# A change to a kernel

A Trainium2 kernel in raw Bass. Each change is traced through the code before it is run; then its result is given, and at the end why.

## The inputs

The reference program's inputs, by name, type and shape:

~~~text
L0_attn_x: float32 [4, 1024, 128]
L0_attn_wq: float32 [128, 1024]
L0_attn_wk_down: float32 [128, 64]
L0_attn_wv_down: float32 [128, 64]
L0_attn_wk_up: float32 [32, 128]
L0_attn_wv_up: float32 [32, 128]
L0_attn_wo: float32 [1024, 128]
L0_ffn_rhs: float32 [128, 128]
L1_attn_W_KQV: float32 [384, 128]
L1_attn_W_O: float32 [128, 128]
L1_ffn_W1: float32 [512, 128]
L1_ffn_b1: float32 [512]
L1_ffn_W2: float32 [128, 512]
L1_ffn_b2: float32 [128]
~~~

## The kernel

This version passes the check below. Parts that the changes do not touch are left out, as marked.

~~~python
from contextlib import ExitStack
import numpy as np
import concourse.bass as bass
from concourse import mybir
F32 = mybir.dt.float32
BF16 = mybir.dt.bfloat16
ACT = mybir.ActivationFunctionType
ALU = mybir.AluOpType
AX = mybir.AxisListType
P = 128
B, T, D = 4, 1024, 128
TILES = T // P
HALF = TILES // 2
NEG = -1.0e30
LOWEST = -3.0e38
MAGIC = 1.5 * 2.0 ** 23
EPS = 1e-5
H0, HD0, LAT = 8, 128, 32
H1, HD1, FF = 16, 8, 512
HU = 4
UNITS = (2, H1 // HU)
WIDTH = (HU * LAT + 2 * LAT, 3 * HU * HD1)
VW = (64, 32)
VD = (LAT, HD1)
SCALE = (float(HD0) ** -0.5, float(HD1) ** -0.5)
E_STEPS = [(c, i, j) for c in range(2) for i in range(4 * c + 4) for j in range(HU)]
GROUPS = [(c, i) for c in range(2) for i in range(4 * c + 4)]
M_STEPS = [(j, t, h) for j in range(HU) for t in range(TILES) for h in range(1 + t // HALF)]
NE, NM, NG = len(E_STEPS), len(M_STEPS), len(GROUPS)
E_RING, M_RING = 2, 3
SLOTS = (
    {0: ["K0"], 2: ["Q0"], 4: ["K1"], 5: ["X0"], 7: ["X1"], 8: ["Q1"], 9: ["G0"], 11: ["G1"], 12: ["Q2"], 13: ["J0"], 14: ["J1"],
     15: ["Q3"], 16: ["J2"], 17: ["J3"], 25: ["F0"], 27: ["F1"], 31: ["R0"], 33: ["R1"], 46: ["R2"], 47: ["R3"]},
    {0: ["K0"], 2: ["Q0"], 5: ["K1"], 9: ["G0"], 10: ["Q1"], 11: ["X0"], 12: ["X1"], 14: ["J0"], 16: ["J1"],
     25: ["F0"], 31: ["R0"], 47: ["R1"]},
)
SPLIT_SLOTS = ((19, 23, 27, 34), (21, 23, 24, 26))
ROTATE_SLOT = 17
VALUES_SLOT = 8
TAKE_SLOTS = (22, 7)
TAIL = (
    {18: ["A0h0"], 19: ["A1h0"], 20: ["Yh0"], 21: ["A0h1"], 22: ["A1h1"], 23: ["Yh1"],
     32: ["QXh0"], 34: ["FFh0"], 38: ["QXh1"], 40: ["FFh1"]},
    {17: ["Ah0"], 18: ["Zh0"], 20: ["Ah1"], 21: ["Zh1"], 32: ["XTh0"], 34: ["XTh1"],
     36: [f"H{k}h{h}" for h in range(2) for k in range(4)], 41: ["Oh0"], 43: ["Oh1"]},
)
TAIL_PARTS = (
    {21: [("add", 0)], 24: [("add", 1)], 25: [("norm", 0)], 28: [("quantise", 0)], 31: [("norm", 1)], 34: [("quantise", 1)],
     36: [("product", 0)], 41: [("product", 1)], 43: [("out", 0)], 46: [("out", 1)]},
    {19: [("add", 0)], 22: [("add", 1)], 28: [("norm", 0)], 31: [("norm", 1)],
     42: [("product", 0)], 44: [("product", 1)], 47: [("out", 0), ("out", 1)]},
)
NORM_SLOTS = ({21: [0], 24: [1], 36: [2], 41: [3]}, {20: [0], 23: [1], 42: [2], 44: [3]})
SPLIT_COST = (3000, 900)
VECTOR_COPIES = (("K0",), ("K0",))
PV_LAG = 6
def pv_due(s):
    if s - PV_LAG < 2 or 16 <= s - PV_LAG < 18:
        return 0 if s - PV_LAG < 2 else 16
    behind = {8: 2, 9: 4, 24: 18, 25: 20}
    return behind[s] if s in behind else min(NE, s - PV_LAG + 1)
def in_unit(layer, name, u, has1, has2, prev, tail):
    if name in SLOTS_NAMES[layer]:
        kind = name[0]
        if kind in "KQR":
            return has1
        if kind == "X":
            return has2 and u == UNITS[layer] - 2
        if kind == "J":
            return has2
        return prev if kind == "G" else True
    return tail
SLOTS_NAMES = [[x for names in SLOTS[l].values() for x in names] for l in range(2)]
REDO_SECOND = ("R2", "R1")
LAST_REDO = ("R3", "R1")
TAIL_NAMES = [[x for names in TAIL[l].values() for x in names] for l in range(2)]
PE_ROUND = {"Y": 1000, "H": 900, "O": 3600}
PART = {"add": 1900, "norm": 1600, "quantise": 3000, "product": 2600, "out": 1400}
M_FIRST, M_LAST, NEG_LAST = 3, 44, 30
C0, C1 = 400, 900
def spread_maxima(layer, rounds, has2, tail, beside):
    time, other = [], []
    for e, (c, i, j) in enumerate(E_STEPS):
        w = 512 - P * max(0, i - 4 * c)
        time.append(C0 + w * (1.3 if layer == 0 else 0.9) + sum(PE_ROUND.get(x[0], C1) for x in rounds[e]))
        o = sum(700 for x in rounds[e] if x[0] in "FG") + sum(600 * (layer + 1) for x in rounds[e] if x in VECTOR_COPIES[layer])
        o += 1300 // (layer + 1) if e in TAKE_SLOTS else 0
        o += SPLIT_COST[layer] if has2 and e in SPLIT_SLOTS[layer] else 0
        o += sum(PART[x] for x, h in TAIL_PARTS[layer].get(e, [])) if tail else 0
        for ev in beside.get(e, []):
            time[-1] += C1 if ev[0] == "round" else 0
            o += PART[ev[2]] if ev[0] == "part" else 0
        other.append(o)
    cost = [170 + 1.04 * min(512, P * (t + 1) - 512 * h) for j, t, h in M_STEPS]
    span = range(M_FIRST, M_LAST + 1)
    scale = (sum(cost) + sum(other[e] for e in span)) / sum(time[e] for e in span)
    due, left, done = [], 0.0, 0
    for e in range(NE):
        if e in span:
            left += scale * time[e] - other[e]
        while done < NM and e >= M_FIRST and (e >= M_LAST or cost[done] <= left or (e >= NEG_LAST and done < NM // 2)):
            left -= cost[done]
            done += 1
        due.append(done)
    return due
class Unit:
    def __init__(self, layer, b, u, base, has1=True, has2=True, prev=True, tail=False, beside=None):
        self.b, self.u, self.base = b, u, base
        self.n = b * UNITS[layer] + u
        self.par = u % 2
        self.has1, self.has2, self.prev, self.tail = has1, has2, prev, tail
        self.rounds = {}
        for e in range(NE):
            names = SLOTS[layer].get(e, []) + TAIL[layer].get(e, [])
            self.rounds[e] = [x for x in names if in_unit(layer, x, u, has1, has2, prev, tail)]
        self.beside = beside or {}
        self.names = []
        for e in range(NE):
            self.names += self.rounds[e] + [(ev[1], ev[2]) for ev in self.beside.get(e, []) if ev[0] == "round"]
        self.due = spread_maxima(layer, self.rounds, has2, tail, self.beside) + [0]
        self.negmax = (self.due.index(next(d for d in self.due if d >= NM // 2)), M_LAST)
    def at(self, name):
        return self.base + self.names.index(name)
def lead_script(l):
    rounds = lambda kinds, end="": [("round", l, x + end) for k in kinds for x in SLOTS_NAMES[l] if x[0] == k]
    out = [("round", l, "X0"), ("round", l, "X1")] + rounds("J", "u0") + ([("rotate", l, 0)] if l else [])
    out += [("split", l, 0, stage) for stage in range(4)] + rounds("KQ")
    out += [("maxima", l, m, m + 4) for m in range(0, NM, 4)] + [("negmax", l, 0), ("negmax", l, 1)] + rounds("R")
    out += [("values", l)] + rounds("J", "u1") + ([("rotate", l, 1)] if l else [])
    return out + [("split", l, 1, stage) for stage in range(4)]
def close_script(l):
    out = [[("flush", l)], [("take", l)]] + [[("round", l, x)] for x in SLOTS_NAMES[l] if x[0] == "G"]
    for e in range(NE):
        out += [[("part", l, part, h)] for part, h in TAIL_PARTS[l].get(e, []) if part not in ("add", "product")]
        for x in TAIL[l].get(e, []):
            out.append([("round", l, x)])
            if x[0] in "YZFO":
                out[-1].append(("part", l, "add" if x[0] in "YZ" else "product", int(x[-1])))
                out[-1].append(("norm", l, int(x[-1]) + (0 if x[0] in "YZ" else 2)))
    return out
def bridge():
# ... lines 142 to 147 left out
    for m, e in enumerate(at[:NM]):
        early.setdefault(e, []).append(("maxima", 1, m, m + 1))
    between = [("flush", 0), ("take", 0), ("clear", 1, 1)] + rest[:1] + [("round", 0, "G0"), ("round", 0, "G1")] + rest[1:]
    late = {e: group for e, group in zip(CLOSE_SLOTS, close[4:])}
    assert len(close[4:]) == len(CLOSE_SLOTS) and len(at) >= NM
    return early, between, late
LEAD_SLOTS = ((2, "round", ["X0"]), (4, "round", ["X1"]), (6, "round", ["J0u0"]), (8, "round", ["J1u0"]), (11, "rotate", [0]),
              (15, "split", [0]), (19, "round", ["K0"]), (20, "round", ["Q0"]), (21, "round", ["K1"]), (23, "round", ["Q1"]),
              (34, "negmax", [0]), (36, "round", ["R0"]), (38, "values", [0]), (40, "round", ["J0u1"]), (42, "round", ["J1u1"]),
              (46, "negmax", [1]), (47, "round", ["R1"]))
LEAD_MAXIMA = range(22, 46)
CLOSE_SLOTS = (3, 4, 6, 7, 8, 9, 11, 13, 15, 17, 19, 21, 23, 25, 28, 30)
EARLY, BETWEEN, LATE = bridge()
SCRIPTS = (lead_script(0), BETWEEN, [ev for group in close_script(1) for ev in group])
class Plan:
    def __init__(self, layer, start, before=None):
        U = UNITS[layer]
        script = [(ev[1], ev[2]) for ev in SCRIPTS[layer] if ev[0] == "round"]
        base = start + len(script)
        self.before = before
        self.start, self.script = start, script
        self.head = Unit(layer, 0, 0, base, prev=False, beside=LATE if layer == 1 else None)
        base += len(self.head.names)
        self.layer, self.first = layer, base
# ... lines 172 to 175 left out
        for n in range(self.loops * U + 1, B * U):
            self.end.append(Unit(layer, n // U, n % U, base, has1=n + 1 < B * U, has2=n + 2 < B * U, tail=n % U == 0,
                                 beside=EARLY if layer == 0 and n == B * U - 1 else None))
            base += len(self.end[-1].names)
        self.close = base
        self.next_head = None
    def units(self, b):
        out, at = [], 0
        per = 0
        U = UNITS[self.layer]
# ... lines 186 to 194 left out
    def lead_at(self, name):
        key = (self.layer, name)
        if self.before and key in self.before.end[-1].names:
            return self.before.end[-1].at(key)
        return self.start + self.script.index(key)
    def close_at(self, name):
        key = (self.layer, name)
        script = [(ev[1], ev[2]) for ev in SCRIPTS[self.layer + 1] if ev[0] == "round"]
        return self.close + script.index(key) if key in script else self.next_head.at(key)
def two_layers(nc, x_d, wq_d, wkd_d, wvd_d, wku_d, wvu_d, wo_d, rhs_d, wkqv_d, wo1_d, w1_d, b1_d, w2_d, b2_d,
# ... lines 205 to 207 left out
    with ctx:
        def sb(name, shape, dt=F32):
            return ctx.enter_context(nc.sbuf_tensor(name, shape, dt))
        def views(name, size, *tensors):
            whole, out = sb(name, [P, size]), []
            for offset, shape, dt in tensors:
                n = int(np.prod(shape)) // (2 if dt == BF16 else 1)
                assert offset + n <= size
                v = whole[:, offset:offset + n]
                v = v.bitcast(BF16) if dt == BF16 else v
                names = [f"a{k}" for k in range(len(shape))]
                pattern = f"p ({' '.join(names)}) -> p {' '.join(names)}"
                out.append(v.rearrange(pattern, **dict(zip(names, shape))) if len(shape) > 1 else v)
            return out
        def sem(name):
            return ctx.enter_context(nc.semaphore(name))
# ... lines 224 to 263 left out
        KT = sb("KT", [P, 2, 4, T], BF16)
        V = [sb("V0", [P, 2, TILES, VW[0]]), sb("V1", [P, 2, TILES, HU * VW[1]])]
# ... lines 266 to 268 left out
        OT = sb("OT", [P, 2, 2, 512])
# ... lines 270 to 285 left out
        ps_st = [ctx.enter_context(nc.psum_tensor(f"ps_st{i}", [P, 512], F32)) for i in range(E_RING)]
        ps_s = [ctx.enter_context(nc.psum_tensor(f"ps_s{i}", [P, 512], F32)) for i in range(M_RING)]
        ps_acc = [ctx.enter_context(nc.psum_tensor(f"ps_acc{i}", [P, 512], F32)) for i in range(2)]
        pt = ctx.enter_context(nc.psum_tensor("pt", [P, 512], F32))
# ... lines 290 to 297 left out
        S = []
        for l in range(2):
            S.append({n: sem(f"{n}_{l}") for n in (
                "xs_in", "xr_in", "xs_used", "xr_free", "pt_full", "pt_free", "split_done", "rope_done",
                "st_full", "st_free", "masked", "pv_done", "acc_free", "s_full", "s_free",
                "negmax_done", "v_ready", "act_ready", "stats_ready", "rstd_ready", "mid_ready", "x_ready", "out_ready", "out_done0", "out_done1",
                "chain")})
# ... lines 305 to 310 left out
        mid_d = nc.dram_tensor("between_layers", (B, T, D), F32, kind="Internal").ap()
# ... lines 312 to 314 left out
        def chunk_cols(c, i):
            lo = P * max(0, i - 4 * c)
            return lo, 512 - lo
        def key_cols(t, h):
            return 512 * h, min(512, P * (t + 1) - 512 * h)
        def has_diagonal(t, h):
            return h == t // HALF
        def tokens(dram, b):
            if isinstance(b, int):
                return dram[b]
            return dram[bass.ds(b, 1)].rearrange("a p t d -> (a p) t d")
        def hidden_bank(name):
            return pt if int(name[1]) % 2 == 0 else ps_acc[0]
        def slots_out(l, name, par):
            k = int(name[1])
            if name[0] == "K":
                return KT[:, par, k, :]
            if l == 0:
                return QT[:, par, k + (4 if name[0] == "R" else 0), :]
            return QT1[:, par, k + (2 if name[0] == "R" else 0), :]
# ... lines 335 to 353 left out
            def load_tokens(l, b):
                sp.wait_ge(S[l]["xs_used"], b)
                if l == 1:
                    for h in range(2):
                        sp.wait_ge(S[0][f"out_done{h}"], b * 16 + 32)
                sp.dma_start(xs[:, :, :], tokens(x_v if l == 0 else mid_v, b)).then_inc(S[l]["xs_in"], 16)
            def load_residual(l, b):
                sp.wait_ge(S[l]["xr_free"], b + 1)
                sp.dma_start(xr[:, :, :], tokens(x_v if l == 0 else mid_v, b)).then_inc(S[l]["xr_in"], 16)
            def store(l, b):
                for h in range(2):
                    sp.wait_ge(S[l]["out_ready"], b * 2 + h + 1)
                    sp.dma_start(tokens(mid_v if l == 0 else out_v, b)[:, HALF * h:HALF * h + HALF, :], x2[:, h, :, :]).then_inc(S[l][f"out_done{h}"], 16)
# ... lines 367 to 384 left out
        def _(pe):
            layers = []
            def setup(k, need=None):
                if need is not None:
                    pe.wait_ge(setup_mid, need)
                if k:
                    pe.wait_ge(setup_free, k)
# ... lines 392 to 427 left out
            def layer(l):
                s, plan, U = S[l], plans[l], UNITS[l]
                wp = wp0 if l == 0 else wp1
                def transfer(index, fill, banks=1):
                    pe.wait_ge(s["pt_free"], index + 2 - banks)
                    fill().then_inc(s["pt_full"], 1)
                def prep_round(index, name, b, u, n):
                    par = u % 2
                    k = int(name[1])
                    def fill():
                        if name[0] == "X":
                            for t in range(HALF):
                                last = pe.transpose(pt[:, P * t:P * t + P], xs[:, HALF * k + t, :], ident[:, :])
                            return last
                        if name[0] == "J":
                            w, tiles = WIDTH[l], (2 if l == 0 else 4)
                            for t in range(tiles):
                                at = tiles * k + t
                                last = pe.matmul(pt[:, w * t:w * t + w], xT[:, P * at:P * at + P], wp[:, u, :], start=True, stop=True)
                                if at == 0 and u == 0:
                                    last.then_inc(s["xs_used"], 1)
                            return last
                        for t in range(TILES):
                            if l == 0:
                                src = {"K": ka, "Q": qa0, "R": qa1[:, par]}[name[0]][:, t, k, :]
                            else:
                                slots = k_slots if name[0] == "K" else q_slots[:, par]
                                src = slots[:, HU * t + 2 * k:HU * t + 2 * k + 2, :].rearrange("p a n -> p (a n)")
                            last = pe.transpose(pt_b[:, P * t:P * t + P], src, ident_b[:, :])
                        return last
                    if name == "X0":
                        pe.wait_ge(s["xs_in"], b * 16 + 16)
                    if name == "K0":
                        pe.wait_ge(s["split_done"], n + 2)
                    if name[0] == "R" and name in ("R0", REDO_SECOND[l]):
                        pe.wait_ge(s["negmax_done"], n * 2 + (1 if name == "R0" else 2))
                    transfer(index, fill)
                def m_step(m, n, par):
                    j, t, h = M_STEPS[m]
                    k0, w = key_cols(t, h)
                    pe.wait_ge(s["s_free"], n * NM + m + 1)
                    if l == 0:
                        q, k = QT[:, par, j, P * t:P * t + P], KT[:, par, 0, k0:k0 + w]
                    else:
                        q, k = QT1[:, par, j // 2, P * t:P * t + P], KT[:, par, j, k0:k0 + w]
                    pe.matmul(ps_s[m % M_RING][:, 0:w], q, k, start=True, stop=True).then_inc(s["s_full"], 1)
                def e_step(e, n, par):
                    c, i, j = E_STEPS[e]
                    lo, w = chunk_cols(c, i)
                    out = ps_st[e % E_RING][:, 0:w]
                    pe.wait_ge(s["st_free"], n * NE + e + 1)
                    qs = slice(512 * c + lo, 512 * c + 512)
                    ks = slice(P * i, P * i + P)
                    if l == 0:
                        pe.matmul(out, KT[:, par, 0, ks], QT[:, par, j, qs], start=True, stop=False)
                        pe.matmul(out, KT[:, par, 1, ks], QT[:, par, 4 + j, qs], start=False, stop=True).then_inc(s["st_full"], 1)
                    else:
                        pe.matmul(out, KT[:, par, j, ks], QT1[:, par, 2 + j // 2, qs], start=True, stop=True).then_inc(s["st_full"], 1)
                def pv_step(p, n, par):
# ... lines 487 to 489 left out
                    if j == 0:
# ... lines 491 to 496 left out
                        if i == 0:
                            pe.wait_ge(s["acc_free"], n * 2 + c + 1)
                    rows = slice(VW[l] * (j % (P // VW[l])), VW[l] * (j % (P // VW[l])) + VW[l])
                    acc = ps_acc[j // 2] if l == 0 else ps_acc[c]
                    v = V[0][:, par, i, :] if l == 0 else V[1][:, par, i, VW[1] * j:VW[1] * j + VW[1]]
                    last = pe.matmul(acc[rows, lo:512], v, probs[:, g % 3, j, 0:w], start=(i == 0), stop=(i == 4 * c + 3))
                    if j == HU - 1:
                        last.then_inc(s["pv_done"], 1)
                def finish(index, name, n):
                    c, k = (0 if name[0] == "F" else 1), int(name[1])
                    def fill():
                        for t in range(HALF):
                            last = pe.transpose(pt[:, P * t:P * t + P], OT[:, c, k, P * t:P * t + P], ident[:, :])
                        return last
                    pe.wait_ge(s["acc_free"], n * 2 + (c + 1 + (1 if l == 0 else 2)))
                    transfer(index, fill)
                def tail(index, name, b, n):
# ... lines 514 to 516 left out
                    def fill():
# ... lines 518 to 543 left out
                        return last
                    if kind in ("A0", "A") and h == 0:
                        pe.wait_ge(s["act_ready"], b * (2 * U) + 2 * U)
                    if kind == "QX":
# ... lines 548 to 550 left out
                    if name == "H1h0":
                        pe.wait_ge(s["acc_free"], n * 2 + 3)
                    transfer(index, fill, 2 if kind[0] == "H" and name != "H0h0" else 1)
                def one_round(x, index, name):
                    if name[0] in "KQR":
                        prep_round(index, name, x.b, (x.u + 1) % U, x.n + 1)
                    elif name[0] == "X" and name != "XTh0" and name != "XTh1":
                        prep_round(index, name, x.b + 1, 0, x.n + 2)
                    elif name[0] == "J":
                        prep_round(index, name, x.b, (x.u + 2) % U, x.n + 2)
                def unit(x):
                    for e in range(NE):
                        if e == (3 if l == 0 else 2):
                            pe.wait_ge(s["pt_free"], x.base + 1)
                        e_step(e, x.n, x.par)
                        maxima = list(range(x.due[e - 1], x.due[e])) if x.has1 else []
                        for k, name in enumerate(x.rounds[e] + [None]):
                            if name is None:
                                pass
                            elif name in TAIL_NAMES[l]:
                                tail(x.at(name), name, x.b - 1, x.n)
                            elif name[0] in "FG":
                                finish(x.at(name), name, x.n - (name[0] == "G"))
                            else:
                                one_round(x, x.at(name), name)
                            share = len(maxima) if name is None else -(-len(maxima) // (len(x.rounds[e]) + 1 - k))
                            for m in maxima[:share]:
                                if m % (NM // HU) == 0 and (l == 0 or m % (NM // 2) == 0):
                                    q = f"Q{m // (NM // HU)}" if l == 0 else f"Q{m // (NM // 2)}"
                                    pe.wait_ge(s["pt_free"], x.at(q) + 2)
                                m_step(m, x.n + 1, 1 - x.par)
                            maxima = maxima[share:]
                        if x.prev:
                            for p in range(pv_due(NE + e - 1), pv_due(NE + e)):
                                pv_step(p, x.n - 1, 1 - x.par)
                        for p in range(pv_due(e - 1), pv_due(e)):
                            pv_step(p, x.n, x.par)
                        for ev in x.beside.get(e, []):
                            layers[ev[1]][0](ev)
                def perform(ev):
                    if ev[0] == "round":
# ... lines 592 to 598 left out
                        else:
                            if name == "K0" and l == 1:
                                pe.wait_ge(keys_clear, 1)
                            prep_round(plan.lead_at(name), name, 0, 0, 0)
                    elif ev[0] == "maxima":
                        if ev[2] == 0:
                            pe.wait_ge(s["pt_free"], plan.lead_at("Q3" if l == 0 else "Q0") + 2)
                        if l == 1 and ev[2] == NM // 2:
                            pe.wait_ge(s["pt_free"], plan.lead_at("Q1") + 2)
                        for m in range(ev[2], ev[3]):
                            m_step(m, 0, 0)
# ... lines 610 to 629 left out
        def _(act):
            layers = []
            for l in range(2):
                act.sem_inc(S[l]["st_free"], E_RING)
                act.sem_inc(S[l]["v_ready"], 1)
            def layer(l):
                s, plan, U = S[l], plans[l], UNITS[l]
                def copy_out(index, dst, src):
                    act.wait_ge(s["pt_full"], index + 1)
                    act.activation(dst, src, ACT.Copy).then_inc(s["pt_free"], 1)
                def second_keys(name, par):
                    act.activation(KT[64:128, par, 2 * int(name[1]) + 1, :], pt_b[64:128, :], ACT.Copy).then_inc(s["pt_free"], 1)
                def prep_round(index, name, b, u, n, later=False):
                    k = int(name[1])
                    par = u % 2
                    if name[0] == "X":
                        copy_out(index, xT[:, 512 * k:512 * k + 512], pt[:, :])
                    elif name[0] == "J":
                        w, tiles = WIDTH[l], (2 if l == 0 else 4)
                        if k == 0:
                            act.wait_ge(s["split_done"], n + 1)
                            act.wait_ge(s["v_ready"], n + 1)
                        copy_out(index, qkv[:, tiles * k:tiles * k + tiles, 0:w],
                                 pt[:, 0:tiles * w].rearrange("p (t w) -> p t w", w=w))
                    elif name not in VECTOR_COPIES[l]:
                        if name[0] == "K" and l == 1:
                            act.wait_ge(s["pt_full"], index + 1)
                            act.activation(KT[0:64, par, 2 * k, :], pt_b[0:64, :], ACT.Copy)
                            if not later:
                                second_keys(name, par)
                        else:
                            copy_out(index, slots_out(l, name, par), pt_b)
                def e_step(e, n):
                    c, i, j = E_STEPS[e]
                    lo, w = chunk_cols(c, i)
                    g = e // HU
                    if j == 0:
                        act.wait_ge(s["pv_done"], n * NG + g + 1)
                    act.wait_ge(s["st_full"], n * NE + e + 1)
                    act.activation(probs[:, g % 3, j, 0:w], ps_st[e % E_RING][:, 0:w], ACT.Exp, scale=SCALE[l]).then_inc(s["st_free"], 1)
                def tail(index, name, b):
                    h, kind = int(name[-1]), name[:-2]
                    if kind in ("A0", "A1", "A"):
                        k = int(kind[1]) if l == 0 else 0
                        copy_out(index, aT[:, h, k, :], pt[:, :])
                    elif kind == "QX":
                        copy_out(index, qT[:, :], pt_b[:, 0:512])
                    elif kind == "XT":
                        copy_out(index, aT[:, h, 1, :], pt[:, :])
                    elif kind[0] == "H":
                        k = int(kind[1])
                        act.wait_ge(s["pt_full"], index + 1)
                        act.activation(hT[:, h, k, :], hidden_bank(name)[:, :], ACT.Gelu, bias=b1[:, k:k + 1]).then_inc(s["pt_free"], 1)
                def values(n, par, used):
                    if used is not None:
                        act.wait_ge(s["pv_done"], used)
                    if l == 0:
                        act.activation(V[0][:, par, :, 0:LAT], qkv[:, :, HU * LAT + LAT:], ACT.Copy).then_inc(s["v_ready"], 1)
                    else:
                        act.activation(V[1][:, par, :, :].rearrange("p t (j w) -> p t j w", w=VW[1])[:, :, :, 0:HD1],
                                       qkv[:, :, 2 * HU * HD1:3 * HU * HD1].rearrange("p t (j d) -> p t j d", d=HD1),
                                       ACT.Copy).then_inc(s["v_ready"], 1)
                def unit(x):
                    for e in range(NE):
                        if e == VALUES_SLOT and x.has1:
                            values(x.n + 1, 1 - x.par, x.n * NG + 3)
                        e_step(e, x.n)
                        for name in x.rounds[e - 1] if l == 1 and e else []:
                            if name[0] == "K" and name not in VECTOR_COPIES[l]:
                                second_keys(name, 1 - x.par)
                        for name in x.rounds[e]:
                            if name in TAIL_NAMES[l]:
                                tail(x.at(name), name, x.b - 1)
                            elif name[0] in "KQR":
                                prep_round(x.at(name), name, x.b, (x.u + 1) % U, x.n + 1, later=True)
                            elif name[0] in "XJ":
                                prep_round(x.at(name), name, x.b, (x.u + 2) % U, x.n + 2)
                        for ev in x.beside.get(e, []):
                            layers[ev[1]][0](ev)
                def perform(ev):
                    if ev[0] == "round":
                        name = ev[2]
                        if name in TAIL_NAMES[l]:
                            tail(plan.close_at(name), name, B - 1)
                        elif name[0] == "J":
                            prep_round(plan.lead_at(name), name[:2], 0, int(name[3]), int(name[3]))
                        elif name[0] != "G":
                            prep_round(plan.lead_at(name), name, 0, 0, 0)
                    elif ev[0] == "values":
                        act.wait_ge(s["pt_free"], plan.lead_at("J3u0" if l == 0 else "J1u0") + 2)
                        values(0, 0, None)
                return perform, unit
            layers.extend([layer(0), layer(1)])
            for l in range(2):
                for ev in SCRIPTS[l]:
                    layers[ev[1]][0](ev)
                layers[l][1](plans[l].head)
                with act.Fori(0, plans[l].loops) as b:
                    for x in plans[l].units(b):
                        layers[l][1](x)
                for x in plans[l].end:
                    layers[l][1](x)
            for ev in SCRIPTS[2]:
                layers[ev[1]][0](ev)
        @block.gpsimd
        def _(pool):
            layers = []
            steps = [0]
            def then(ins):
                steps[0] += 1
                ins.then_inc(pool_chain, 1)
                pool.wait_ge(pool_chain, steps[0])
            pool.memset(ident[:, :], 0.0)
            pool.memset(ident_b[:, :], 0.0)
            pool.memset(ones[:, :], 1.0)
            pool.memset(minus_half[:, :], -0.5)
            then(pool.memset(causal[:, :], 0.0))
            pool.affine_select(out=ident[:, :], in_=ident[:, :], compare_op=ALU.not_equal, fill=1.0, base=0,
                               pattern=[[-1, P]], channel_multiplier=1)
            pool.affine_select(out=ident_b[:, :], in_=ident_b[:, :], compare_op=ALU.not_equal, fill=1.0, base=0,
                               pattern=[[-1, P]], channel_multiplier=1)
            then(pool.affine_select(out=causal[:, 384:512], in_=causal[:, 384:512], compare_op=ALU.is_ge, fill=NEG,
                                    base=0, pattern=[[-1, P]], channel_multiplier=1))
            pool.memset(qa1[:, :, :, :, :], 0.0)
            pool.memset(ka[:, :, 1, :], 0.0)
# ... lines 755 to 761 left out
            def layer(l):
# ... lines 763 to 780 left out
                def mask(e, n):
                    c, i, j = E_STEPS[e]
                    if i < 4 * c:
                        return
                    pool.wait_ge(s["st_free"], n * NE + (E_RING + e + 1))
                    pool.sem_inc(passed_pool, 1)
                    p = probs[:, (e // HU) % 3, j, 0:P]
                    pool.affine_select(out=p, in_=p, compare_op=ALU.is_ge, fill=0.0, base=0, pattern=[[1, P]],
                                       channel_multiplier=-1).then_inc(s["masked"], 1)
                def norm(k, par):
                    pool.wait_ge(s["stats_ready"], k + 1)
                    pool.sem_inc(passed_pool, 1)
                    pool.tensor_scalar(var[:, par, :], mv[:, par, :, 1], EPS, None, ALU.add).then_inc(s["rstd_ready"], 1)
                    pool.wait_ge(s["rstd_ready"], 2 * k + 1)
                    pool.tensor_tensor(rstd[:, par, :], var[:, par, :], minus_half[:, :], ALU.pow).then_inc(s["rstd_ready"], 1)
                def unit(x):
                    for e in range(NE):
                        mask(e, x.n)
                        if l == 1 and x.has2 and e == ROTATE_SLOT:
                            rotate(x.n + 2, x.at("J1") + 2)
                        for k in NORM_SLOTS[l].get(e, []) if x.tail else []:
                            norm((x.b - 1) * 4 + k, k % 2)
                        for ev in x.beside.get(e, []):
                            layers[ev[1]][0](ev)
                def perform(ev):
                    if ev[0] == "clear":
                        pool.wait_ge(S[0]["st_free"], (B * UNITS[0] - 1 + ev[2]) * NE + E_RING)
                        pool.memset(KT[:, ev[2], :, :], 0.0).then_inc(keys_clear, 1)
                    elif ev[0] == "rotate":
                        rotate(ev[2], plan.lead_at(f"J1u{ev[2]}") + 2)
                    elif ev[0] == "norm":
                        norm((B - 1) * 4 + ev[2], ev[2] % 2)
# ... lines 813 to 826 left out
        def _(dve):
            layers = []
            count = [0]
            def run(chain, ins):
                count[0] += 1
                ins.then_inc(chain, 1)
            def settle(chain):
                dve.wait_ge(chain, count[0])
# ... lines 835 to 839 left out
            def setup_round(k):
                dve.wait_ge(setup_full, k + 1)
# ... lines 842 to 897 left out
            for l in range(2):
                s = S[l]
                dve.sem_inc(s["s_free"], M_RING)
                dve.sem_inc(s["acc_free"], 1 if l == 0 else 2)
                dve.sem_inc(s["split_done"], 1)
                for h in range(2):
                    dve.sem_inc(s[f"out_done{h}"], 16)
                dve.sem_inc(s["xr_free"], 1)
                dve.sem_inc(s["pv_done"], 3)
            def layer(l):
                s, plan, U = S[l], plans[l], UNITS[l]
                chain = s["chain"]
                def copy_out(index, dst, src):
                    dve.wait_ge(s["pt_full"], index + 1)
                    return dve.tensor_copy(dst, src)
# ... lines 913 to 940 left out
                    def put(slots, side, part, ats):
                        for at in ats:
                            last = dve.tensor_copy(slots[:, :, at:at + HD1], part[:, side, :, :])
                        return last
# ... lines 945 to 960 left out
                        put(k_slots, 1, part_m, (8, 24))
                        dve.tensor_tensor(qs[:, :, 40:48], rope[:, 3, 0, :, :], part_m[:, 0, :, :], ALU.subtract)
                        dve.tensor_tensor(k_slots[:, :, 32:40], rope[:, 3, 1, :, :], part_m[:, 1, :, :], ALU.subtract).then_inc(s["split_done"], 1)
                def prep_round(index, name, par):
                    if name in VECTOR_COPIES[l]:
                        k = int(name[1])
                        if l == 0:
                            copy_out(index, slots_out(l, name, par), pt_b).then_inc(s["pt_free"], 1)
                        else:
                            copy_out(index, KT[0:64, par, 2 * k, :], pt_b[0:64, :])
                            dve.tensor_copy(KT[64:128, par, 2 * k + 1, :], pt_b[64:128, :]).then_inc(s["pt_free"], 1)
                def m_step(m, n):
                    j, t, h = M_STEPS[m]
                    k0, w = key_cols(t, h)
                    dve.wait_ge(s["s_full"], n * NM + m + 1)
                    dst, src = mx[:, j, t, h:h + 1], ps_s[m % M_RING][:, 0:w]
                    if has_diagonal(t, h):
                        dve.wait_ge(s["s_free"], n * NM + (m + M_RING - 1))
                        dve.sem_inc(passed_dve, 1)
                        dve.tensor_tensor_reduce(out=scratch[:, m % 2, 0:w], in0=src, in1=causal[:, 512 - w:512], scale=1.0,
                                                 scalar=LOWEST, op0=ALU.add, op1=ALU.max, accum_out=dst).then_inc(s["s_free"], 1)
                    else:
                        dve.reduce_max(dst, src, axis=AX.X).then_inc(s["s_free"], 1)
                def negmax(n, par, half):
                    hs = slice(2 * half, 2 * half + 2)
                    dve.wait_ge(s["s_free"], n * NM + (NM // 2 * (half + 1) + M_RING))
                    a = mt[:, half, :].rearrange("p (j t) -> p j t", j=2)
                    run(chain, dve.tensor_reduce(a, mx[:, hs, :, :], AX.X, ALU.max, negate=True))
                    settle(chain)
                    if l == 0:
                        slot = [qa1[:, par, :, hs, 2 * LAT + k].rearrange("p t j -> p j t") for k in range(2)]
                    else:
                        slot = [q_slots[:, par, :, 48 + k].rearrange("p (t j) -> p j t", j=HU)[:, hs, :] for k in range(2)]
                    run(chain, dve.tensor_copy(slot[0], a))
                    settle(chain)
                    dve.tensor_tensor(slot[1], a, slot[0], ALU.subtract).then_inc(s["negmax_done"], 1)
                def take_acc(c, n):
                    dve.wait_ge(s["pv_done"], n * NG + (3 + 4 + 8 * c))
                    if l == 0:
                        dve.tensor_copy(OT[:, c, 0, :], ps_acc[0][:, :])
                        dve.tensor_copy(OT[:, c, 1, :], ps_acc[1][:, :]).then_inc(s["acc_free"], 1)
                    else:
                        dve.tensor_copy(OT[:, c, 0, :], ps_acc[c][:, :]).then_inc(s["acc_free"], 1)
                def finish(index, name, u):
                    c, k = (0 if name[0] == "F" else 1), int(name[1])
                    nh, w, d = P // VW[l], VW[l], VD[l]
                    o = pt[:, :].rearrange("p (t j w) -> p t j w", t=HALF, w=w)
                    dve.wait_ge(s["pt_full"], index + 1)
                    rs = rsum[:, :, 0:nh]
                    run(chain, dve.reciprocal(rs, o[:, :, :, d]))
                    settle(chain)
                    base = HU * d * u + nh * d * k
                    dst = act_out[:, HALF * c:HALF * c + HALF, base:base + nh * d].rearrange("p t (j d) -> p t j d", d=d)
                    run(chain, dve.tensor_tensor(dst, o[:, :, :, 0:d], rs.unsqueeze(3).to_broadcast([P, HALF, nh, d]), ALU.mult))
                    settle(chain)
                    dve.sem_inc(s["pt_free"], 1)
                    if name[1] == ("1" if l == 0 else "0"):
                        dve.sem_inc(s["act_ready"], 1)
                def statistics(src, k):
                    for t in range(HALF):
                        last = dve.bn_stats(stats[:, t, :], src[:, t, :])
                    run(chain, last)
                    settle(chain)
                    for t in range(HALF):
                        last = dve.bn_aggr(mv[:, k % 2, t, :], stats[:, t, :])
                    last.then_inc(s["stats_ready"], 1)
                def normalise(dst, src, b, k):
                    dve.wait_ge(s["stats_ready"], b * 4 + k + 1)
                    run(chain, dve.tensor_tensor(xm[:, :, :], src, mv[:, k % 2, :, 0].unsqueeze(2).to_broadcast([P, HALF, D]), ALU.subtract))
                    settle(chain)
                    dve.wait_ge(s["rstd_ready"], b * 8 + 2 * k + 2)
                    return dve.tensor_tensor(dst, xm[:, :, :], rstd[:, k % 2, :].unsqueeze(2).to_broadcast([P, HALF, D]), ALU.mult)
                def tail_part(part, h, b, at):
                    bc = lambda v: v.unsqueeze(2).to_broadcast([P, HALF, D])
                    y = pt[:, :].rearrange("p (t d) -> p t d", d=D)
                    if part == "add":
                        dve.wait_ge(s["xr_in"], b * 16 + 16)
                        dve.wait_ge(s["pt_full"], at(f"Yh{h}" if l == 0 else f"Zh{h}") + 1)
                        dve.tensor_tensor(r[:, h, :, :], y, xr[:, HALF * h:HALF * h + HALF, :], ALU.add).then_inc(s["pt_free"], 1)
                        dve.wait_ge(s["pt_free"], at(f"Yh{h}" if l == 0 else f"Zh{h}") + 2)
                        if h == 1:
                            dve.sem_inc(s["xr_free"], 1)
                        statistics(r[:, h, :, :], h)
                    elif part == "norm":
                        done = normalise(x1[:, h, :, :], r[:, h, :, :], b, h)
                        if l == 0:
                            run(chain, done)
                        else:
                            done.then_inc(s["x_ready"], 1)
                            dve.wait_ge(s["x_ready"], b * 2 + h + 1)
                            run(chain, dve.tensor_tensor(x1b[:, h, :, :], x1[:, h, :, :], b2[:, :].unsqueeze(1).to_broadcast([P, HALF, D]), ALU.add))
                        settle(chain)
                    elif part == "quantise":
                        amax, scale, inv = (sl[:, h, k, :] for k in range(3))
                        run(chain, dve.tensor_reduce(amax, x1[:, h, :, :], AX.X, ALU.max, apply_absolute_value=True))
                        settle(chain)
                        run(chain, dve.tensor_scalar(scale, amax, 1e-12, 1.0 / 127.0, ALU.max, ALU.mult))
                        settle(chain)
                        run(chain, dve.reciprocal(inv, scale))
                        settle(chain)
                        run(chain, dve.tensor_tensor(xm[:, :, :], x1[:, h, :, :], bc(inv), ALU.mult))
                        settle(chain)
                        run(chain, dve.tensor_scalar(xm[:, :, :], xm[:, :, :], 127.0, -127.0, ALU.min, ALU.max))
                        settle(chain)
                        dve.tensor_scalar(qb[:, h, :, :], xm[:, :, :], MAGIC, MAGIC, ALU.add, ALU.subtract).then_inc(s["mid_ready"], 1)
                        dve.wait_ge(s["mid_ready"], b * 2 + h + 1)
                    elif part == "product":
                        if l == 0:
                            dve.wait_ge(s["pt_full"], at(f"FFh{h}") + 1)
                            dve.tensor_tensor(r[:, h, :, :], y, bc(sl[:, h, 1, :]), ALU.mult).then_inc(s["pt_free"], 1)
                            dve.wait_ge(s["pt_free"], at(f"FFh{h}") + 2)
                            run(chain, dve.tensor_tensor(r[:, h, :, :], r[:, h, :, :], rsb[:, :].unsqueeze(1).to_broadcast([P, HALF, D]), ALU.mult))
                            settle(chain)
                            run(chain, dve.tensor_tensor(r[:, h, :, :], r[:, h, :, :], x1[:, h, :, :], ALU.add))
                            settle(chain)
                        else:
                            dve.wait_ge(s["pt_full"], at(f"Oh{h}") + 1)
                            dve.tensor_tensor(r[:, h, :, :], y, x1b[:, h, :, :], ALU.add).then_inc(s["pt_free"], 1)
                            dve.wait_ge(s["pt_free"], at(f"Oh{h}") + 2)
                        statistics(r[:, h, :, :], h)
                    else:
                        dve.wait_ge(s[f"out_done{h}"], b * 16 + 16)
                        normalise(x2[:, h, :, :], r[:, h, :, :], b, 2 + h).then_inc(s["out_ready"], 1)
                        dve.wait_ge(s["out_ready"], b * 2 + h + 1)
                split = split0 if l == 0 else split1
                def unit(x):
                    for e in range(NE):
                        if e == TAKE_SLOTS[0]:
                            take_acc(0, x.n)
                        if e == TAKE_SLOTS[1] and x.prev:
                            take_acc(1, x.n - 1)
                        for part, h in TAIL_PARTS[l].get(e, []) if x.tail else []:
                            tail_part(part, h, x.b - 1, x.at)
                        for name in x.rounds[e]:
                            if name in TAIL_NAMES[l]:
                                pass
                            elif name[0] in "KQR":
                                prep_round(x.at(name), name, 1 - x.par)
                            elif name[0] in "FG":
                                finish(x.at(name), name, (x.u - (name[0] == "G")) % U)
                        if x.has2 and e in SPLIT_SLOTS[l]:
                            split(x.n + 2, x.par, SPLIT_SLOTS[l].index(e), x.at("J3" if l == 0 else "J1") + 2)
                        if x.has1:
                            for m in range(x.due[e - 1], x.due[e]):
                                m_step(m, x.n + 1)
                            if e in x.negmax:
                                negmax(x.n + 1, 1 - x.par, x.negmax.index(e))
                        for ev in x.beside.get(e, []):
                            layers[ev[1]][0](ev)
                def perform(ev):
                    if ev[0] == "round":
                        name = ev[2]
                        if name[0] in "KQR" and name not in TAIL_NAMES[l]:
                            prep_round(plan.lead_at(name), name, 0)
                        elif name[0] == "G":
                            finish(plan.close_at(name), name, U - 1)
                    elif ev[0] == "clear" and ev[2] == 0:
                        dve.wait_ge(s["pt_free"], plans[0].end[-1].base + 1)
                        dve.memset(q_slots[:, :, :, :], 0.0)
                        run(chain, dve.memset(k_slots[:, :, :], 0.0))
                        settle(chain)
                        run(chain, dve.memset(k_slots[:, :, 48:50], 1.0))
                        settle(chain)
                    elif ev[0] == "split":
                        split(ev[2], ev[2], ev[3], plan.lead_at(f"J{3 if l == 0 else 1}u{ev[2]}") + 2)
                    elif ev[0] == "maxima":
                        for m in range(ev[2], ev[3]):
                            m_step(m, 0)
                    elif ev[0] == "negmax":
                        negmax(0, 0, ev[2])
                    elif ev[0] == "take":
                        take_acc(1, U * B - 1)
                    elif ev[0] == "part":
                        tail_part(ev[2], ev[3], B - 1, plan.close_at)
                return perform, unit
            layers.extend([layer(0), layer(1)])
            for l in range(2):
                for ev in SCRIPTS[l]:
                    layers[ev[1]][0](ev)
                layers[l][1](plans[l].head)
                settle(S[l]["chain"])
                dve.sem_clear(S[l]["chain"])
                count[0] = 0
                with dve.Fori(0, plans[l].loops) as b:
                    for x in plans[l].units(b):
                        layers[l][1](x)
                    dve.sem_inc(passed_dve, 1)
                    settle(S[l]["chain"])
                    dve.sem_clear(S[l]["chain"])
                    count[0] = 0
                for x in plans[l].end:
                    layers[l][1](x)
            for ev in SCRIPTS[2]:
                layers[ev[1]][0](ev)
_ORDER = ["L0_attn_x", "L0_attn_wq", "L0_attn_wk_down", "L0_attn_wv_down", "L0_attn_wk_up", "L0_attn_wv_up", "L0_attn_wo",
          "L0_ffn_rhs", "L1_attn_W_KQV", "L1_attn_W_O", "L1_ffn_W1", "L1_ffn_b1", "L1_ffn_W2", "L1_ffn_b2"]
def rope_tables():
    inv = (np.float32(1.0) / np.float32(10000.0) ** (np.arange(0, HD1, 2, dtype=np.float32) / np.float32(HD1))).astype(np.float32)
    f = np.arange(T, dtype=np.float32)[:, None] * inv[None, :]
    cos = np.repeat(np.cos(f), 2, axis=1)
    sin = np.stack([-np.sin(f), np.sin(f)], axis=-1).reshape(T, HD1)
    lay = lambda a: np.ascontiguousarray(np.tile(a, (1, 2 * HU)).reshape(TILES, P, 2 * HU * HD1).transpose(1, 0, 2)).astype(np.float32)
    return lay(cos), lay(sin)
def kernel(**inputs):
    import concourse.bacc as _bacc
    from concourse.bass_utils import run_bass_kernel_spmd as _run
    nc = _bacc.Bacc("TRN2", target_bir_lowering=False, num_devices=1)
    arrays, args = {}, []
    for name in _ORDER:
        a = np.ascontiguousarray(inputs[name])
        arrays[f"in_{name}"] = a
        args.append(nc.dram_tensor(f"in_{name}", a.shape, F32, kind="ExternalInput").ap())
    for name, a in zip(("rope_cos", "rope_sin"), rope_tables()):
        arrays[name] = a
        args.append(nc.dram_tensor(name, a.shape, F32, kind="ExternalInput").ap())
    args.append(nc.dram_tensor("out", (B, T, D), F32, kind="ExternalOutput").ap())
# ... lines 1177 to 1180 left out
~~~

## The check

Each version is built for the chip and then run in the instruction-level simulator with its race detector on. The run must end, and the outputs must be finite and agree with the reference within bounds. A version can fail by a data race, a semaphore race, a deadlock, NaN or inf, wrong values, a read of memory that it has not written, or a refusal by the build. The simulator fills memory that was never written with NaN and refuses most reads of bytes that still belong to an earlier tile.

## Change 1, to the kernel above

~~~diff
--- before.py
+++ after.py
@@ -32,7 +32,7 @@
     {0: ["K0"], 2: ["Q0"], 4: ["K1"], 5: ["X0"], 7: ["X1"], 8: ["Q1"], 9: ["G0"], 11: ["G1"], 12: ["Q2"], 13: ["J0"], 14: ["J1"],
      15: ["Q3"], 16: ["J2"], 17: ["J3"], 25: ["F0"], 27: ["F1"], 31: ["R0"], 33: ["R1"], 46: ["R2"], 47: ["R3"]},
     {0: ["K0"], 2: ["Q0"], 5: ["K1"], 9: ["G0"], 10: ["Q1"], 11: ["X0"], 12: ["X1"], 14: ["J0"], 16: ["J1"],
-     25: ["F0"], 31: ["R0"], 47: ["R1"]},
+     25: ["F0"], 31: ["R0"], 46: ["R1"]},
 )
 SPLIT_SLOTS = ((19, 23, 27, 34), (21, 23, 24, 26))
 ROTATE_SLOT = 17
@@ -77,14 +77,13 @@
 PE_ROUND = {"Y": 1000, "H": 900, "O": 3600}
 PART = {"add": 1900, "norm": 1600, "quantise": 3000, "product": 2600, "out": 1400}
 M_FIRST, M_LAST, NEG_LAST = 3, 44, 30
-C0, C1 = 400, 900
+C0, C1 = 800, 900
 def spread_maxima(layer, rounds, has2, tail, beside):
     time, other = [], []
     for e, (c, i, j) in enumerate(E_STEPS):
         w = 512 - P * max(0, i - 4 * c)
         time.append(C0 + w * (1.3 if layer == 0 else 0.9) + sum(PE_ROUND.get(x[0], C1) for x in rounds[e]))
         o = sum(700 for x in rounds[e] if x[0] in "FG") + sum(600 * (layer + 1) for x in rounds[e] if x in VECTOR_COPIES[layer])
-        o += 1300 // (layer + 1) if e in TAKE_SLOTS else 0
         o += SPLIT_COST[layer] if has2 and e in SPLIT_SLOTS[layer] else 0
         o += sum(PART[x] for x, h in TAIL_PARTS[layer].get(e, [])) if tail else 0
         for ev in beside.get(e, []):
@@ -680,6 +679,13 @@
                         k = int(kind[1])
                         act.wait_ge(s["pt_full"], index + 1)
                         act.activation(hT[:, h, k, :], hidden_bank(name)[:, :], ACT.Gelu, bias=b1[:, k:k + 1]).then_inc(s["pt_free"], 1)
+                def take_acc(c, n):
+                    act.wait_ge(s["pv_done"], n * NG + (3 + 4 + 8 * c))
+                    if l == 0:
+                        act.activation(OT[:, c, 0, :], ps_acc[0][:, :], ACT.Copy)
+                        act.activation(OT[:, c, 1, :], ps_acc[1][:, :], ACT.Copy).then_inc(s["acc_free"], 1)
+                    else:
+                        act.activation(OT[:, c, 0, :], ps_acc[c][:, :], ACT.Copy).then_inc(s["acc_free"], 1)
                 def values(n, par, used):
                     if used is not None:
                         act.wait_ge(s["pv_done"], used)
@@ -691,6 +697,10 @@
                                        ACT.Copy).then_inc(s["v_ready"], 1)
                 def unit(x):
                     for e in range(NE):
+                        if e == TAKE_SLOTS[0]:
+                            take_acc(0, x.n)
+                        if e == TAKE_SLOTS[1] and x.prev:
+                            take_acc(1, x.n - 1)
                         if e == VALUES_SLOT and x.has1:
                             values(x.n + 1, 1 - x.par, x.n * NG + 3)
                         e_step(e, x.n)
@@ -715,6 +725,8 @@
                             prep_round(plan.lead_at(name), name[:2], 0, int(name[3]), int(name[3]))
                         elif name[0] != "G":
                             prep_round(plan.lead_at(name), name, 0, 0, 0)
+                    elif ev[0] == "take":
+                        take_acc(1, U * B - 1)
                     elif ev[0] == "values":
                         act.wait_ge(s["pt_free"], plan.lead_at("J3u0" if l == 0 else "J1u0") + 2)
                         values(0, 0, None)
@@ -994,13 +1006,6 @@
                     run(chain, dve.tensor_copy(slot[0], a))
                     settle(chain)
                     dve.tensor_tensor(slot[1], a, slot[0], ALU.subtract).then_inc(s["negmax_done"], 1)
-                def take_acc(c, n):
-                    dve.wait_ge(s["pv_done"], n * NG + (3 + 4 + 8 * c))
-                    if l == 0:
-                        dve.tensor_copy(OT[:, c, 0, :], ps_acc[0][:, :])
-                        dve.tensor_copy(OT[:, c, 1, :], ps_acc[1][:, :]).then_inc(s["acc_free"], 1)
-                    else:
-                        dve.tensor_copy(OT[:, c, 0, :], ps_acc[c][:, :]).then_inc(s["acc_free"], 1)
                 def finish(index, name, u):
                     c, k = (0 if name[0] == "F" else 1), int(name[1])
                     nh, w, d = P // VW[l], VW[l], VD[l]
@@ -1085,10 +1090,6 @@
                 split = split0 if l == 0 else split1
                 def unit(x):
                     for e in range(NE):
-                        if e == TAKE_SLOTS[0]:
-                            take_acc(0, x.n)
-                        if e == TAKE_SLOTS[1] and x.prev:
-                            take_acc(1, x.n - 1)
                         for part, h in TAIL_PARTS[l].get(e, []) if x.tail else []:
                             tail_part(part, h, x.b - 1, x.at)
                         for name in x.rounds[e]:
@@ -1128,8 +1129,6 @@
                             m_step(m, 0)
                     elif ev[0] == "negmax":
                         negmax(0, 0, ev[2])
-                    elif ev[0] == "take":
-                        take_acc(1, U * B - 1)
                     elif ev[0] == "part":
                         tail_part(ev[2], ev[3], B - 1, plan.close_at)
                 return perform, unit
~~~

### Trace

1. Hunks in order.
 - `SLOTS[1]`: round `R1` moves from slot 47 to 46.
 - `C0` goes from 400 to 800, and the `TAKE_SLOTS` term leaves `other` in `spread_maxima`. This alters `due`, the number of maxima steps issued by each slot, on PE and DVE.
 - `take_acc` is added on ACT: reads `ps_acc`, writes `OT`, waits `pv_done`, increments `acc_free`. It is called at slots 22 and 7 and from the "take" event.
 - `take_acc` and its three calls leave DVE.

2. `R1` at slot 46 of layer 1. PE waits `negmax_done` at n*2+2. DVE issues that negmax at `M_LAST` = 44, after maxima whose PE steps lie in slots up to 44. DVE slot 44 also has `("product", 1)`, waiting for `Oh1` from PE slot 43. Nothing there needs PE slot 46. The next unit waits `pt_free` >= `x.base + 1` at e == 2, the first step with j//2 = 1, so `QT1[:, par, 3]` is written before its read. Closed.

3. ACT's `take_acc` operands: `act.activation(OT[:, c, 0, :], ps_acc[0][:, :], ACT.Copy)` is an fp32 PSUM read and an SBUF write of 512 columns, which is legal on ScalarE.

4. Is `OT` overwritten while PE still transposes it? DVE used to know of the reads through `pt_full` in `finish`. ACT knows through `st_full`: before `take_acc(0, n)` at slot 22 it has waited for `e_step` 21 of unit n, which PE issued after the F rounds of unit n-1. Before slot 7 it has waited for step 6, after the previous G rounds. The Trainium skill (TensorE) states that matmuls start and complete in program order, so those reads are over.

5. Can ACT's take block the ring? Slot 22 needs `pv_done` >= n*12+7, that is groups 0..3, p = 0..15. `pv_due(21)` = 16, so PE issues them by the end of slot 21. PE's p = 16 waits `acc_free` and is issued at slot 24, since `pv_due(23)` = 16 and `pv_due(24)` = 18. At slot 7 the previous unit needs p up to 47, and `pv_due(53)` = 48, slot 5. The new c = 0 products begin at slot 8. `F0` at 25 and `G0` at 9 follow the takes. No cycle here.

6. Does `acc_free` have two racing sources? DVE gives the initial 1 or 2; ACT's first increment follows `pv_done` of c = 0, which follows PE's wait for that initial value. For layer 0, n = 0, c = 1 the wait is for 2, which needs the take. Ordered.

7. Next, `due`. The constraint is in PE's `unit`:
 `if m % (NM // HU) == 0 and (l == 0 or ...)`, then `pe.wait_ge(s["pt_free"], x.at(q) + 2)`.
 Per j there are 4 + 8 = 12 steps, so NM = 48, and m = 12 waits for `Q1` in layer 0. `transfer(index)` waits for index + 1, so index + 2 means that round's own copy has been freed. `Q1` is issued by PE itself at slot 8. Can `due[7]` exceed 12?

8. Costs. Widths for one j: 128, 256, 384, 512, then (512,128), (512,256), (512,384), (512,512), total 4608. Cost is 12*170 + 1.04*4608 = 6832.3; four of them are 27329.3. The cost of m = 12 alone is 170 + 1.04*128 = 303.1.

9. Time over slots 3..44, layer 0. Widths sum to 512 + 1536 + 1024 + 512 + 20*512 + 1536 + 1024 + 128 = 16512; times 1.3 is 21465.6. C0 gives 42*800 = 33600. Together 55065.6.

10. Plain head unit, no tail and no prev: rounds in the span are 14 (no G), 12600. Time is 67665.6. Other is splits 12000 plus F 1400, so 13400. Scale is 40729.3/67665.6 = 0.602. Time through slot 7 is 1465.6 + 4*1299.2 + 2700 (`K1`, `X0`, `X1`) = 9362.4, giving left = 5636 < 6832. Safe.

11. A unit with u = 0, a tail and has2 (n = 2 or 4). `X0` and `X1` are present, since u == `UNITS[0] - 2` = 0.
 - Rounds in the span from `SLOTS`: 16, 14400. Tail rounds: four A at 900, two Y at 1000, two QX and two FF at 900, 9200. Time is 78665.6.
 - Other: F and G including `FFh0`, `FFh1`: 6*700 = 4200; splits 12000; tail parts at slots 21..43: 1900+1900+1600+3000+1600+3000+2600+2600+1400 = 19600. Sum 35800.
 - Scale is (27329.3 + 35800)/78665.6 = 0.8025.
 - Slots 3..7 hold no F, G, split or tail part, and the take term at slot 7 is gone. Left accumulated is 9362.4*0.8025 = 7513.
 - 7513 - 6832 = 681, which is at least 303, so m = 12 is counted too; then 378 is below the next cost, 436. Hence `due[7]` = 13.

12. The same sum with the old constants: time 61865.6, other 38400 with the two 1300s, scale 1.0625. Through slot 7: 7362.4*1.0625 - 1300 = 6522, below 6832. So m = 12 was not reached before slot 8, and the passing code agrees.

13. Does such a unit exist? `units` is left out in part. `end` carries `tail=n % U == 0` and `has2=n + 2 < B * U`; any n = 2 or 4 there is exactly this case. Inside the loop, the `Unit` defaults are has1, has2 and prev true, and the tail of each batch is issued with `x.b - 1` from a tail unit. `TAIL_PARTS` and `store` need a tail for each of four batches, the last from the closing script, so the units at u = 0 of batches 1 and 2 must carry one.

14. What PE does in slot 7 of that unit: `e_step(7)`, round `X1`, then its share of maxima, with m = 12 among them. PE waits `pt_free` >= `x.at("Q1") + 2`. The names order is `X1`, `Q1`, so only rounds through `X1` have been filled. ACT's copy of `X1` brings `pt_free` to `x.at("X1") + 2` = `x.at("Q1") + 1`, one short. The missing increment comes from ACT's copy of `Q1`, which waits `pt_full` from PE's slot 8. PE is an in-order stream and never gets there.

15. Other units: n = 6 has no has2. Its scale is 51129.3/73265.6 = 0.698, its time through slot 7 is 7562.4, and left is 5277; safe. Layer 1 waits only at m = 24 for `Q1`, slot 10. Its tail unit need not be summed, because layer 0 stops first.

16. Weighing: moving the copies to ACT holds in order, in `OT` and in `acc_free`. The rebalanced `due` puts m = 12 in slot 7, before `Q1` at slot 8, in the first tail unit of layer 0. The wait there depends on a later instruction of the same engine, on every schedule. The forecast is a deadlock.

Verdict before the run: it deadlocks (chance of passing: 4 in 100).

### Result

The version deadlocked.

~~~text
DeadlockException: Deadlock detected!
simulate(): machine quiescent with 6 timeline(s) still parked — deadlock:
  Core 0: ACT waits for PE, PE waits for ACT.
  The program has branches, so an instruction said to be still to come may never run.
  Core 0: ACT is stuck at I-13897 (Activation, kernel.py:668): st_full_0 (Sem118) is 104 and must be >= 105. PE I-954 (Matmult, kernel.py:482) adds 1 on each pass of its loop, and PE is stuck in that loop at I-29895; 239 more instructions would add to it.
  Core 0: PE is stuck at I-29895 (FusedRegOps, just before kernel.py:472): pt_free_0 (Sem115) is 62 and must be >= 63. ACT I-13072 (Activation, kernel.py:638) adds 1 on each pass of its loop, and ACT is stuck in that loop at I-13897; 221 more instructions would add to it.
  Core 0: PL is stuck at I-18825 (EventSemaphore, just before kernel.py:800): st_free_0 (Sem119) is 106 and must be >= 107. ACT I-13046 (Activation, kernel.py:668) adds 1 on each pass of its loop, and ACT is stuck in that loop at I-13897; 239 more instructions would add to it.
  Core 0: SP is stuck at I-29700 (FusedRegOps, just before kernel.py:361): xr_free_0 (Sem113) is 1 and must be >= 2. DVE I-23939 (EventSemaphore, just before kernel.py:1026) would add 1, but comes 174 instructions after I-31395, where DVE is stuck; 2 more instructions would add to it.
  Core 0: DVE is stuck at I-31395 (FusedRegOps, just before kernel.py:992): s_full_0 (Sem123) is 156 and must be >= 157. PE I-1055 (Matmult, kernel.py:472) adds 1 on each pass of its loop, and PE is stuck in that loop at I-29895; 191 more instructions would add to it.
~~~

## Trying a fix

Steps 11 and 14 found this fault. With n = 2, ACT's `st_full_0` at 104 = 2*48 + 8 lacks step 8, DVE's `s_full_0` at 156 = 3*48 + 12 lacks m = 12, and PE's `pt_free_0` is 62, one short of 63. A repair must tie `due` to the Q slots: `C0` = 400 alone still gives 7513 through slot 7.

~~~diff
--- before.py
+++ after.py
@@ -94,9 +94,10 @@
     span = range(M_FIRST, M_LAST + 1)
     scale = (sum(cost) + sum(other[e] for e in span)) / sum(time[e] for e in span)
+    first = {int(x[1]) * (NM // (HU if layer == 0 else 2)): e for e, names in SLOTS[layer].items() for x in names if x[0] == "Q"}
     due, left, done = [], 0.0, 0
     for e in range(NE):
         if e in span:
             left += scale * time[e] - other[e]
-        while done < NM and e >= M_FIRST and (e >= M_LAST or cost[done] <= left or (e >= NEG_LAST and done < NM // 2)):
+        while done < NM and e >= max(M_FIRST, first.get(done, 0)) and (e >= M_LAST or cost[done] <= left or (e >= NEG_LAST and done < NM // 2)):
             left -= cost[done]
             done += 1
~~~

Maxima 12, 24 and 36 of layer 0 can no longer precede slots 8, 12 and 15, and 24 of layer 1 cannot precede slot 10. In those slots PE fills the Q round before its maxima, and ACT can copy it. PE and DVE share `due`, and the held steps follow at once, before `NEG_LAST`. The remaining risk is a race that the deadlock hid, in the moved takes or `R1`; steps 2 and 4 to 6 speak against one. Chance of passing: 88 in 100.

The patched version passed the check.

The run confirms that the build and the simulated run now complete, with the moved takes, `C0` = 800 and `R1` at 46 kept; the patched version was not run on a chip. It cures the fault and gives up only maxima earlier than their Q slot. "A repair must tie `due` to the Q slots" is too strong: moving `Q1` to an earlier slot of `SLOTS[0]` is another place to mend.

## Why change 1 failed

The deciding rule comes from the code: a wait whose increment depends on a later instruction of the same stream. Before the change nothing enforced the order; only the value 6522, below 6832, kept m = 12 out of slot 7. A chip would hang too (not run); the Trainium skill page on debugging hangs lists unsatisfiable semaphore waits as a cause.

The trace in hindsight. The forecast was right, and steps 11 and 14 decided it. The recount gives the same values for cost 6832.3, time 78665.6, scale 0.8025, and 6522 for the passing constants. Step 15 says that layer 1 waits only at m = 24; the same condition also holds at m = 0, for `Q0`, which is issued at slot 2, before `M_FIRST` = 3, so that wait is harmless. Step 13 rested partly on left-out lines of `units`; the message settles it by placing the stall in unit n = 2. The message shows ACT parked at its wait for `e_step(8)`, just before the copy of `Q1` in its stream; this fits step 14, since both need PE's slot 8. The failing run said nothing on the `OT` and `acc_free` orders of steps 4 to 6 in later units; the patched version keeps the takes on ACT, and its run, race detector on, reported nothing against them.

To carry over. When a cost constant moves work between slots of an in-order engine, recompute for each kind of unit the first slot at which each gated step falls, and check that the round it waits for comes before it in the stream of that same engine.
